# A change to a kernel

A Trainium2 kernel in raw Bass. Each change is traced through the code before it is run; then its result is given, and at the end why.

## The inputs

From the reference program:

~~~python
kernel_name = 'mk_xattn_ffn_d2_seqx_r8_f94c9b'
~~~

The reference program's inputs, by name, type and shape:

~~~text
x: float32 [128, 64, 128]
ctx_1024: float32 [128, 64, 128]
L0_xattn_Wq: float32 [128, 512]
L0_xattn_Wk: float32 [128, 512]
L0_xattn_Wv: float32 [128, 512]
L0_xattn_Wo: float32 [512, 128]
L0_xattn_bo: float32 [128]
L0_ffn_scale: float32 [128]
L0_ffn_gate_w: float32 [16, 128]
L0_ffn_gate_b: float32 [16]
L0_ffn_mlp1_w: float32 [16, 256, 128]
L0_ffn_mlp1_b: float32 [16, 256]
L0_ffn_mlp2_w: float32 [16, 128, 128]
L0_ffn_mlp2_b: float32 [16, 128]
L1_xattn_Wq: float32 [128, 128]
L1_xattn_Wk: float32 [128, 128]
L1_xattn_Wv: float32 [128, 128]
L1_xattn_Wo: float32 [128, 128]
L1_xattn_bo: float32 [128]
L1_ffn_choice: float32 [8, 128]
L1_ffn_W1: float32 [8, 128, 512]
L1_ffn_W2: float32 [8, 512, 128]
~~~

## The kernel

This version passes the check below. Parts that the changes do not touch are left out, as marked.

~~~python
from contextlib import ExitStack
import concourse.bass as bass
from concourse import mybir
F32 = mybir.dt.float32
F32R = mybir.dt.float32r
ALU = mybir.AluOpType
ACT = mybir.ActivationFunctionType
AX = mybir.AxisListType
P = 128
D = 128
SEQ = 64
TILE = 512
SUBS = TILE // P
ROWS = TILE // SEQ
H0, DH0 = 8, 64
H1, DH1 = 16, 8
E0, K0 = 16, 4
E1, K1, F1 = 8, 2, 512
C1 = F1 // P
EPS = 1e-5
ALPHA, LIMIT = 1.702, 7.0
LOW = -3.0e38
COST = dict(k0=640, v0=900, k1=880, v1=900, T=500, S0=900, PT0=500, PV0=900, gate=500, rT=900, rb=900,
            h0=640, y0=870, q1=880, S1=1800, PT1=1000, PV1=1500, oT=500, wo=900, h1=640, y1=870)
def attention_and_first_experts():
    steps = [("ctx_split", 0), ("ln_stats", 1), ("ln_apply", 1)]
    for j in range(H0):
        steps += [("k0", j), ("v0", j)]
        if j == 3:
            steps += [("T", 1)]
    for j in range(SUBS + 3):
        if 0 <= j - 2 < SUBS:
            steps += [("PT0", j - 2)]
        if j < SUBS:
            steps += [("S0", j), ("sub0", j)]
        if 0 <= j - 1 < SUBS:
            steps += [("norm0", j - 1)]
        if 0 <= j - 3 < SUBS:
            steps += [("PV0", j - 3)]
    steps += [("res0", 0), ("ln_stats", 2), ("k1", 0), ("ln_apply", 2), ("T", 2), ("gate", 0)]
    steps += [("route_a", 0), ("h0", 0), ("route_b", 0), ("h0", 1), ("route_c", 0), ("s0", 0), ("rT", 0),
              ("rb", 0)]
    for e in range(2, E0 + 3):
        if e < E0:
            steps += [("h0", e)]
        if e - 1 < E0:
            steps += [("s0", e - 1)]
        if e - 2 < E0:
            steps += [("y0", e - 2)]
        if 0 <= e - 3 < E0:
            steps += [("acc0", e - 3)]
    steps += [("ln_stats", 3), ("ln_apply", 3), ("v1", 0), ("v1", 1), ("T", 3), ("q1", 0)]
    for j in range(SUBS + 3):
        if 0 <= j - 2 < SUBS:
            steps += [("PT1", j - 2)]
        if j < SUBS:
            steps += [("S1", j), ("sub1", j)]
        if 0 <= j - 1 < SUBS:
            steps += [("norm1", j - 1)]
        if 0 <= j - 3 < SUBS:
            steps += [("PV1", j - 3)]
    steps += [("oT", 0), ("wo", 0), ("res1", 0), ("ln_stats", 4), ("ln_apply", 4), ("T", 4), ("gate", 1),
              ("route_a", 1), ("route_b", 1), ("route_c", 1)]
    return steps
def second_experts():
    steps = []
    for j in range(E1 * C1 + 2):
        if j < E1 * C1:
            steps += [("h1", j), ("s1", j)]
        if j >= 2:
            steps += [("y1", j - 2)]
            if (j - 2) % C1 == C1 - 1:
                steps += [("acc1", (j - 2) // C1)]
    return steps + [("store", 0)]
def woven(a, b, lead):
    total_a = sum(COST.get(n, 0) for n, _ in a) - lead
    total_b = sum(COST.get(n, 0) for n, _ in b)
    out, done_a, done_b, at = [], -lead, 0, 0
    for name, j in a:
        out.append(("A", name, j))
        done_a += COST.get(name, 0)
        while at < len(b) and done_b * total_a <= done_a * total_b and done_a > 0:
            out.append(("B", *b[at]))
            done_b += COST.get(b[at][0], 0)
            at += 1
    return out + [("B", *s) for s in b[at:]]
A_STEPS = attention_and_first_experts()
B_STEPS = second_experts()
WOVEN = woven(A_STEPS, B_STEPS, 4000)
def banks_of(name, j):
    if name in ("k0", "h0"):
        return [j % 2]
    if name in ("v0", "y0"):
        return [2 + j % 2]
    if name == "v1":
        return [1 + j]
    if name in ("k1", "q1", "gate", "oT"):
        return [0]
    if name in ("rT", "wo"):
        return [1]
    if name == "rb":
        return [2]
    if name == "T":
        return [4]
    if name == "S0":
        return [j % 2]
    if name == "PT0":
        return [2 + j % 2]
    if name == "S1":
        return [0, 1]
    if name == "PT1":
        return [2, 3]
    if name in ("PV0", "PV1"):
        return [4] if j == SUBS - 1 else []
    if name == "h1":
        return [5 + j % 2]
    if name == "y1":
        return [7] if j % C1 == C1 - 1 else []
    return []
ROUTE_STEPS, POOL_STEPS = 8, 9
USES = {b: [s for s in A_STEPS + B_STEPS if b in banks_of(*s)] for b in range(8)}
def use(bank, name, j, t):
    return t * len(USES[bank]) + USES[bank].index((name, j)) + 1
def xffn_kernel(nc, x, ctxT, wq0T, wk0T, wv0T, wo0, bo0, scale0, gw0T, gb0, w10T, b10, w20T, b20,
                wq1T, wk1T, wv1T, wo1T, bo1, gw1T, w11, w21, out):
    TILES = x.shape[0]
    with ExitStack() as ctx:
        def sb(name, shape, dt=F32):
            return ctx.enter_context(nc.sbuf_tensor(name, shape, dt))
        def sem(name):
            return ctx.enter_context(nc.semaphore(name))
# ... lines 132 to 139 left out
        w21_sb = sb("w21_sb", [P, E1 * C1, D])
# ... lines 141 to 144 left out
        gw0 = sb("gw0", [P, E0])
        gw1 = sb("gw1", [P, E1])
        b1c = sb("b1c", [P, E0])
        b2r = sb("b2r", [E0, D])
# ... lines 149 to 154 left out
        minus_half = sb("minus_half", [P, SUBS])
        ctx_t = sb("ctx_t", [P, TILE])
        op_hi = sb("op_hi", [P, TILE], F32R)
        op_lo = sb("op_lo", [P, TILE], F32R)
        in1_hi = sb("in1_hi", [P, TILE], F32R)
        in1_lo = sb("in1_lo", [P, TILE], F32R)
        x_in = sb("x_in", [P, SUBS, D])
        x1 = sb("x1", [P, SUBS, D])
        x3 = sb("x3", [P, SUBS, D])
        acc = sb("acc", [P, SUBS, D])
        z = sb("z", [P, SUBS, D])
        tz = sb("tz", [P, SUBS, D])
        zT = sb("zT", [P, TILE])
        kp = sb("kp", [P, H0, TILE])
        vp = sb("vp", [P, ROWS, TILE])
        Kb = sb("Kb", [P, H1, TILE])
        ex = sb("ex", [P, 2, 2 * TILE])
        pt = sb("pt", [P, 2, 2 * TILE])
        th1 = sb("th1", [P, 2, TILE])
        s1 = sb("s1", [P, 3, TILE])
        g0, th0, s0 = vp[:, 0:2, :], vp[:, 2:4, :], vp[:, 4:6, :]
        V1, qT, o1 = kp[:, 0:2, :], kp[:, 2, :], kp[:, 3, :]
        oT, kT = kp[:, 4, :], vp[:, 6, :]
        rT = vp[0:E0, 7, :]
        raw11, raw10 = Kb[:, 0:8, :], Kb[:, 8:12, :]
        st = sb("st", [P, SUBS, 6])
        mv = sb("mv", [P, SUBS, 2])
        ve = sb("ve", [P, SUBS])
        rstd = sb("rstd", [P, SUBS])
        ms = sb("ms", [P, SUBS])
        rt = sb("rt", [P, SUBS])
        mx = sb("mx", [P, 2, H1])
        sm = sb("sm", [P, 2, H1])
        ri = sb("ri", [P, 2, H1])
        gl0 = sb("gl0", [P, SUBS, E0 + 8 - K0])
        gl1 = sb("gl1", [P, SUBS, E1 + 8 - K1])
        m8 = sb("m8", [P, SUBS, 8])
        mt0 = sb("mt0", [P, SUBS, 8])
        mt1 = sb("mt1", [P, SUBS, 8])
        rep = sb("rep", [P, SUBS, E0 + 8])
        gd = sb("gd", [P, SUBS, E0])
        msk = sb("msk", [P, SUBS, E0])
        gs = sb("gs", [P, SUBS])
        gr = sb("gr", [P, SUBS])
        r0 = sb("r0", [P, SUBS, E0])
        r1 = sb("r1", [P, SUBS, E1])
        ps01 = ctx.enter_context(nc.psum_tensor("ps01", [P, 2, TILE], F32))
        ps23 = ctx.enter_context(nc.psum_tensor("ps23", [P, 2, TILE], F32))
        ps4 = ctx.enter_context(nc.psum_tensor("ps4", [P, TILE], F32))
        ps56 = ctx.enter_context(nc.psum_tensor("ps56", [P, 2, TILE], F32))
        ps7 = ctx.enter_context(nc.psum_tensor("ps7", [P, TILE], F32))
        BANK = [ps01[:, 0, :], ps01[:, 1, :], ps23[:, 0, :], ps23[:, 1, :], ps4[:, :],
                ps56[:, 0, :], ps56[:, 1, :], ps7[:, :]]
        full = [sem(f"full{b}") for b in range(8)]
        free = [sem(f"free{b}") for b in range(8)]
        loaded = {n: sem(f"loaded_{n}") for n in ("qk0", "vo0", "w1s", "w10", "w11", "small", "w20", "w21")}
        x_loaded, ctx_loaded, stored = sem("x_loaded"), sem("ctx_loaded"), sem("stored")
# ... lines 212 to 216 left out
        prep_a = sem("prep_a")
# ... lines 218 to 228 left out
        exp_done = sem("exp_done")
        sum_done = sem("sum_done")
        inv_done = sem("inv_done")
        prob_ready = sem("prob_ready")
# ... lines 233 to 239 left out
        th1_ready = sem("th1_ready")
        SOFT = 2 * SUBS
        def at_least(eng, s, value):
            if not isinstance(value, int) or value > 0:
                eng.wait_ge(s, value)
        def wait_full(eng, b, name, j, t):
            eng.wait_ge(full[b], use(b, name, j, t))
        def wait_emptied(eng, b, name, j, t):
            at_least(eng, free[b], use(b, name, j, t))
        def wait_free(eng, b, name, j, t):
            at_least(eng, free[b], use(b, name, j, t) - 1)
        def wait_apart(eng, s, value):
            eng.wait_ge(s, value)
            eng.sem_inc(waited_apart, 1)
        def first(t):
            return isinstance(t, int) and t == 0
        def one(t):
            return slice(t, t + 1) if isinstance(t, int) else bass.ds(t, 1)
        def tiles(eng, step):
            for name, j in A_STEPS:
                step(name, j, 0)
            for part, name, j in WOVEN:
                step(name, j, 1 if part == "A" else 0)
            with eng.Fori(1, TILES - 2) as i:
                for part, name, j in WOVEN:
                    step(name, j, i + 1 if part == "A" else i)
            for part, name, j in WOVEN:
                step(name, j, TILES - 1 if part == "A" else TILES - 2)
            for name, j in B_STEPS:
                step(name, j, TILES - 1)
        block = ctx.enter_context(nc.Block())
        @block.sync
        def _(sp):
            def load_tile(t):
                sp.dma_start(ctx_t[:, :], ctxT[one(t)].rearrange("o p n -> (o p) n")).then_inc(ctx_loaded, 16)
                sp.dma_start(x_in[:, :, :], x[one(t)].rearrange("o p s d -> (o p) s d")).then_inc(x_loaded, 16)
            sp.dma_start(ex[0:DH0, 0, :], wk0T).then_inc(loaded["qk0"], 16)
            sp.dma_start(ex[0:DH0, 1, :], wq0T).then_inc(loaded["qk0"], 16)
            sp.dma_start(pt[0:DH0, 0, :], wv0T).then_inc(loaded["vo0"], 16)
            sp.dma_start(pt[0:DH0, 1, :], wo0).then_inc(loaded["vo0"], 16)
# ... lines 280 to 290 left out
            sp.dma_start(w20[:, :, :], w20T).then_inc(loaded["w20"], 16)
            sp.dma_start(w21_sb[:, :, :], w21).then_inc(loaded["w21"], 16)
            def step(name, j, t):
                if name == "k1":
# ... lines 295 to 303 left out
                elif name == "store":
                    wait_emptied(sp, 7, "y1", E1 * C1 - 1, t)
                    sp.dma_start(out[one(t)].rearrange("o p s d -> (o p) s d"), acc[:, :, :]).then_inc(stored, 16)
            tiles(sp, step)
            sp.wait_ge(stored, 16 * TILES)
        @block.tensor
        def _(pe):
            def mm3(dst, l_hi, l_lo, r_hi, r_lo):
                pe.matmul(dst, l_hi, r_lo, start=True, stop=False)
                pe.matmul(dst, l_lo, r_hi, start=False, stop=False)
                return pe.matmul(dst, l_hi, r_hi, start=False, stop=True)
# ... lines 315 to 327 left out
            def step(name, j, t):
# ... lines 329 to 336 left out
                elif name == "v0":
                    b = 2 + j % 2
                    if first(t) and j == 0:
                        pe.wait_ge(prep_a, 2)
                    wait_free(pe, b, name, j, t)
                    row = ctx_t[:, SEQ * j:SEQ * j + SEQ]
                    pe.matmul(BANK[b][0:SEQ, :], row, Cw[:, 0, :, :], start=True, stop=True)
                    pe.matmul(BANK[b][SEQ:P, :], row, Cw[:, 1, :, :], start=True, stop=True).then_inc(full[b], 1)
                elif name == "k1":
                    if first(t):
# ... lines 347 to 349 left out
                elif name == "T":
                    pe.wait_ge(z_ready, 4 * t + j)
                    wait_free(pe, 4, name, j, t)
                    src = tz if j == 2 else z
                    for s in range(SUBS):
                        mm = pe.transpose(BANK[4][:, P * s:P * s + P], src[:, s, :], ident[:, :])
                    mm.then_inc(full[4], 1)
                elif name == "S0":
                    b = j % 2
                    if j == 0:
                        wait_emptied(pe, 4, "T", 1, t)
                        wait_emptied(pe, 1, "k0", H0 - 1, t)
                    wait_free(pe, b, name, j, t)
                    for r in range(2):
                        tok = slice(P * j + SEQ * r, P * j + SEQ * r + SEQ)
                        mm = pe.matmul(BANK[b][SEQ * r:SEQ * r + SEQ, :], zT[:, tok], kp[:, :, tok],
                                       start=True, stop=True)
                    mm.then_inc(full[b], 1)
                elif name == "PT0":
                    b = 2 + j % 2
                    pe.wait_ge(prob_ready, SOFT * t + j + 1)
                    wait_free(pe, b, name, j, t)
                    for i in range(H0 // 2):
                        mm = pe.transpose(BANK[b][:, P * i:P * i + P], ex[:, j % 2, P * i:P * i + P], ident[:, :])
                    mm.then_inc(full[b], 1)
                elif name == "PV0":
                    wait_emptied(pe, 2 + j % 2, "PT0", j, t)
                    if j == 0:
                        wait_free(pe, 4, name, SUBS - 1, t)
                    for i in range(H0 // 2):
                        for r in range(2):
                            mm = pe.matmul(BANK[4][SEQ * r:SEQ * r + SEQ, P * j:P * j + P],
                                           pt[:, j % 2, P * i + SEQ * r:P * i + SEQ * r + SEQ],
                                           vp[:, 2 * j + r, P * i:P * i + P],
                                           start=(i == 0), stop=(i == H0 // 2 - 1), skip_group_check=True)
                    if j == SUBS - 1:
                        mm.then_inc(full[4], 1)
                elif name == "gate":
                    wait_emptied(pe, 4, "T", 4 if j else 2, t)
                    wait_free(pe, 0, name, j, t)
                    if first(t) and j == 0:
                        pe.wait_ge(loaded["small"], 128)
                    n = E1 if j else E0
                    for s in range(SUBS):
                        mm = pe.matmul(BANK[0][:, n * s:n * s + n], zT[:, P * s:P * s + P],
                                       gw1[:, :] if j else gw0[:, :], start=True, stop=True, skip_group_check=True)
                    mm.then_inc(full[0], 1)
                elif name == "rT":
# ... lines 398 to 427 left out
                elif name == "v1":
                    wait_free(pe, 1 + j, name, j, t)
                    if first(t) and j == 0:
                        pe.wait_ge(prep_v, 4)
                    for n in range(ROWS // 2):
                        tok = slice(SEQ * (4 * j + n), SEQ * (4 * j + n) + SEQ)
                        for r in range(2):
                            mm = pe.matmul(BANK[1 + j][SEQ * r:SEQ * r + SEQ, P * n:P * n + P], ctx_t[:, tok],
                                           wv1[:, r, :], start=True, stop=True, skip_group_check=True)
                    mm.then_inc(full[1 + j], 1)
                elif name == "q1":
                    wait_emptied(pe, 4, "T", 3, t)
                    wait_free(pe, 0, name, j, t)
                    pe.matmul(BANK[0], wq1[:, :], zT[:, :], start=True, stop=True).then_inc(full[0], 1)
                elif name == "S1":
                    if j == 0:
                        wait_emptied(pe, 0, "q1", 0, t)
                        pe.wait_ge(banded, 16 * H1 * (t + 1))
                    for b in range(2):
                        wait_free(pe, b, name, j, t)
                        for r in range(2):
                            tok = slice(P * j + SEQ * r, P * j + SEQ * r + SEQ)
                            mm = pe.matmul(BANK[b][SEQ * r:SEQ * r + SEQ, :], qT[:, tok], Kb[:, 8 * b:8 * b + 8, tok],
                                           start=True, stop=True)
                        mm.then_inc(full[b], 1)
                elif name == "PT1":
                    pe.wait_ge(prob_ready, SOFT * t + SUBS + j + 1)
                    for b in (2, 3):
                        wait_free(pe, b, name, j, t)
                        for i in range(4):
                            col = P * (4 * (b - 2) + i)
                            mm = pe.transpose(BANK[b][:, P * i:P * i + P], ex[:, j % 2, col:col + P], ident[:, :])
                        mm.then_inc(full[b], 1)
                elif name == "PV1":
                    wait_emptied(pe, 3, "PT1", j, t)
                    if j == 0:
                        wait_free(pe, 4, name, SUBS - 1, t)
                    for i in range(H1 // 2):
                        for r in range(2):
                            row = 2 * j + r
                            col = P * (row % 4) + 16 * i
                            mm = pe.matmul(BANK[4][SEQ * r:SEQ * r + SEQ, P * j + 16 * i:P * j + 16 * i + 16],
                                           pt[:, j % 2, P * i + SEQ * r:P * i + SEQ * r + SEQ],
                                           V1[:, row // 4, col:col + 16], start=True, stop=True,
                                           skip_group_check=True)
                    if j == SUBS - 1:
                        mm.then_inc(full[4], 1)
                elif name == "oT":
                    wait_emptied(pe, 4, "PV1", SUBS - 1, t)
                    wait_free(pe, 0, name, j, t)
                    for s in range(SUBS):
                        mm = pe.transpose(BANK[0][:, P * s:P * s + P], o1[:, P * s:P * s + P], ident[:, :])
                    mm.then_inc(full[0], 1)
                elif name == "wo":
# ... lines 482 to 486 left out
                    mm.then_inc(full[1], 1)
                elif name == "h1":
                    b = 5 + j % 2
                    if j == 0:
                        pe.wait_ge(split_ready, 3 * t + 3)
                    wait_free(pe, b, name, j, t)
                    mm3(BANK[b], w11_hi[:, j, :], w11_lo[:, j, :], in1_hi[:, :], in1_lo[:, :]).then_inc(full[b], 1)
                elif name == "y1":
                    c = j % C1
                    wait_emptied(pe, 5 + j % 2, "h1", j, t)
                    if c == 0:
                        wait_free(pe, 7, name, j + C1 - 1, t)
                    if first(t) and j == 0:
                        pe.wait_ge(prep_a, 4)
                    for s in range(SUBS):
                        mm = pe.matmul(BANK[7][:, P * s:P * s + P], s1[:, j % 3, P * s:P * s + P], w21_sb[:, j, :],
                                       start=(c == 0 and s == 0), stop=(c == C1 - 1), skip_group_check=True)
                    if c == C1 - 1:
                        mm.then_inc(full[7], 1)
            tiles(pe, step)
        @block.scalar
        def _(act):
            act.wait_ge(prep_products, 1)
            act.activation(A_hi[:, :, :], ps01[:, :, :].rearrange("p a (b d) -> p (a b) d", d=D), ACT.Copy,
                           scale=DH0 ** -0.5).then_inc(prep_a, 1)
            act.wait_ge(prep_products, 2)
            act.activation(Cw[:, :, :, :], ps23[:, :, :].rearrange("p a (b d) -> p a b d", d=D),
                           ACT.Copy).then_inc(prep_a, 1)
            def copy_out(b, dst, name, j, t, **how):
                wait_full(act, b, name, j, t)
                act.activation(dst, BANK[b], ACT.Copy, **how).then_inc(free[b], 1)
            def step(name, j, t):
                if name == "k0":
                    copy_out(j % 2, kp[:, j, :], name, j, t)
                elif name == "v0":
                    copy_out(2 + j % 2, vp[:, j, :], name, j, t)
                elif name == "k1":
                    copy_out(0, kT, name, j, t)
                    if first(t):
                        act.wait_ge(loaded["w20"], 16)
                        act.activation(w20[:, :, :], w20[:, :, :], ACT.Copy,
                                       scale=(LIMIT + 1.0) / 2).then_inc(prep_a, 1)
                        act.wait_ge(loaded["w21"], 16)
                        act.activation(w21_sb[:, :, :], w21_sb[:, :, :], ACT.Copy, scale=0.5).then_inc(prep_a, 1)
                elif name == "T":
                    if j == 1:
                        at_least(act, split_ready, 3 * t)
                    copy_out(4, zT[:, :], name, j, t, **({"scale": scale_c[:, 0:1]} if j == 2 else {}))
                elif name in ("sub0", "sub1"):
                    n = j % 2
                    if name == "sub0":
                        wait_emptied(act, n, "S0", j, t)
                        e = ex[:, n, 0:TILE]
                    else:
                        wait_emptied(act, 1, "S1", j, t)
                        e = ex[:, n, :]
                    act.activation(e, e, ACT.Exp).then_inc(exp_done, 1)
                elif name == "PT0":
                    copy_out(2 + j % 2, pt[:, j % 2, 0:TILE], name, j, t)
                elif name == "PT1":
                    for b in (2, 3):
                        copy_out(b, pt[:, j % 2, TILE * (b - 2):TILE * (b - 1)], name, j, t)
                elif name == "route_b":
                    n = E1 if j else E0
                    act.wait_ge(route_step, ROUTE_STEPS * (2 * t + j) + 3)
                    act.activation(gd[:, :, 0:n], gd[:, :, 0:n], ACT.Exp).then_inc(gexp_done, 1)
                elif name == "rT":
                    wait_full(act, 1, name, j, t)
                    act.activation(rT, BANK[1][0:E0, :], ACT.Copy).then_inc(free[1], 1)
                elif name == "h0":
                    wait_emptied(act, j % 2, name, j, t)
                    act.activation(th0[:, j % 2, :], g0[:, j % 2, :], ACT.Tanh, scale=ALPHA / 2)\
                       .then_inc(th0_ready, 1)
                elif name == "v1":
                    copy_out(1 + j, V1[:, j, :], name, j, t)
                elif name == "q1":
                    copy_out(0, qT, name, j, t, scale=DH1 ** -0.5)
                elif name == "PV1" and j == SUBS - 1:
                    copy_out(4, o1, name, j, t)
                elif name == "oT":
                    copy_out(0, oT, name, j, t)
                elif name == "h1":
                    wait_full(act, 5 + j % 2, name, j, t)
                    act.activation(th1[:, j % 2, :], BANK[5 + j % 2], ACT.Tanh, scale=0.5).then_inc(th1_ready, 1)
            tiles(act, step)
        @block.vector
        def _(dve):
            dve.wait_ge(prep_a, 1)
            dve.scalar_tensor_tensor(out=A_lo[:, :, :], in0=ps01[:, :, :].rearrange("p a (b d) -> p (a b) d", d=D),
                                     scalar=DH0 ** -0.5, in1=A_hi[:, :, :].bitcast(F32), op0=ALU.mult,
                                     op1=ALU.subtract).then_inc(prep_v, 1)
            def softmax_shift(b, heads, e, name, j, t, n):
                wait_full(dve, b, name, j, t)
                s = BANK[b].rearrange("p (h m) -> p h m", h=8)
                m = mx[:, j % 2, 8 * (b if heads == H1 else 0):][:, 0:8]
                dve.tensor_reduce(m, s, AX.X, ALU.max).then_inc(max_done, 1)
                dve.wait_ge(max_done, n)
                dve.tensor_tensor(e.rearrange("p (h m) -> p h m", h=8), s,
                                  m.unsqueeze(2).to_broadcast([P, 8, SEQ]), ALU.subtract).then_inc(free[b], 1)
            def step(name, j, t):
                if name == "ln_stats":
                    src = x_in if j == 1 else x1 if j < 4 else x3
                    if j == 1:
                        dve.wait_ge(x_loaded, 16 * t + 16)
                    elif j == 2:
                        wait_emptied(dve, 4, "PV0", SUBS - 1, t)
                    elif j == 3:
                        wait_emptied(dve, 3, "y0", E0 - 1, t)
                    else:
                        wait_emptied(dve, 1, "wo", 0, t)
                    for s in range(SUBS):
# ... lines 598 to 603 left out
                elif name == "ln_apply":
# ... lines 605 to 608 left out
                    for s in range(SUBS):
                        ins = dve.tensor_scalar(z[:, s, :], src[:, s, :], mv[:, s, 0:1], rstd[:, s:s + 1],
                                                ALU.subtract, ALU.mult)
                    if j == 2:
                        for s in range(SUBS):
                            ins = dve.tensor_scalar(tz[:, s, :], src[:, s, :], mv[:, s, 0:1], rt[:, s:s + 1],
                                                    ALU.subtract, ALU.mult)
                    ins.then_inc(z_ready, 1)
                    if first(t) and j == 1:
                        dve.wait_ge(loaded["w11"], 16)
                        raw = raw11.rearrange("p a (b f) -> p (a b) f", f=P)
# ... lines 620 to 624 left out
                        for r in range(2):
                            pairs = wv1[:, r, :].rearrange("p (i r d) -> p i r d", r=2, d=DH1)
                            ins = dve.memset(pairs[:, :, 1 - r, :], 0.0)
                        ins.then_inc(prep_v, 1)
                elif name == "sub0":
                    softmax_shift(j % 2, H0, ex[:, j % 2, 0:TILE], "S0", j, t, 3 * SUBS * t + j + 1)
                elif name == "sub1":
                    for b in range(2):
                        softmax_shift(b, H1, ex[:, j % 2, TILE * b:TILE * b + TILE], "S1", j, t,
                                      3 * SUBS * t + SUBS + 2 * j + b + 1)
                elif name in ("norm0", "norm1"):
                    h, k = (H0, j) if name == "norm0" else (H1, SUBS + j)
                    n = SOFT * t + k + 1
                    dve.wait_ge(exp_done, n)
                    dve.tensor_reduce(sm[:, j % 2, 0:h], ex[:, j % 2, 0:SEQ * h].rearrange("p (h m) -> p h m", h=h),
                                      AX.X, ALU.add).then_inc(sum_done, 1)
                    dve.wait_ge(sum_done, n)
                    dve.reciprocal(ri[:, j % 2, 0:h], sm[:, j % 2, 0:h]).then_inc(inv_done, 1)
                elif name == "res0":
                    wait_full(dve, 4, "PV0", SUBS - 1, t)
                    dve.wait_ge(bias_added, 2 * t + 1)
                    flat = x1[:, :, :].rearrange("p s d -> p (s d)")
                    dve.tensor_tensor(flat, BANK[4], flat, ALU.add).then_inc(free[4], 1)
                elif name == "res1":
                    wait_full(dve, 1, "wo", 0, t)
                    dve.wait_ge(bias_added, 2 * t + 2)
                    flat = x3[:, :, :].rearrange("p s d -> p (s d)")
                    dve.tensor_tensor(flat, BANK[1], flat, ALU.add).then_inc(free[1], 1)
                elif name == "rb":
                    wait_full(dve, 2, name, j, t)
                    dve.wait_ge(x1z_ready, t + 1)
                    flat = x1[:, :, :].rearrange("p s d -> p (s d)")
                    dve.tensor_tensor(flat, BANK[2], flat, ALU.add).then_inc(free[2], 1)
                elif name == "route_a":
                    n, k, gl, mt = (E1, K1, gl1, mt1) if j else (E0, K0, gl0, mt0)
                    r = ROUTE_STEPS * (2 * t + j)
                    wait_full(dve, 0, "gate", j, t)
                    got = BANK[0][:, 0:SUBS * n].rearrange("p (s e) -> p s e", s=SUBS)
                    if j:
                        dve.tensor_copy(gl[:, :, 0:n], got).then_inc(free[0], 1)
                    else:
                        dve.tensor_tensor(gl[:, :, 0:n], got, gb0_b[:, :].unsqueeze(1).to_broadcast([P, SUBS, n]),
                                          ALU.add).then_inc(free[0], 1)
                    dve.wait_ge(consts, 1)
                    wait_emptied(dve, 0, "gate", j, t)
                    for s in range(SUBS):
                        ins = dve.max(m8[:, s, :], gl[:, s, 0:n])
# ... lines 672 to 687 left out
                elif name == "route_c":
# ... lines 689 to 691 left out
                    dve.wait_ge(route_step, r + 5)
                    dve.tensor_tensor(msk[:, :, 0:n], gd[:, :, 0:n], msk[:, :, 0:n], ALU.mult).then_inc(route_step, 1)
                    if not j:
                        dve.wait_ge(route_step, r + 6)
                    dve.tensor_reduce(gs[:, :], (gd if j else msk)[:, :, 0:n], AX.X, ALU.add).then_inc(route_step, 1)
                    dve.wait_ge(route_step, r + 7)
                    dve.reciprocal(gr[:, :], gs[:, :]).then_inc(route_step, 1)
                    dve.wait_ge(route_step, r + 8)
                    dve.tensor_tensor(rr[:, :, :], msk[:, :, 0:n], gr[:, :].unsqueeze(2).to_broadcast([P, SUBS, n]),
                                      ALU.mult).then_inc(route_ready, 1)
                elif name == "h0":
                    b = j % 2
# ... lines 704 to 706 left out
                    dve.tensor_scalar(g0[:, b, :], BANK[b], b1c[:, j:j + 1], LIMIT, ALU.add,
                                      ALU.min).then_inc(free[b], 1)
                elif name == "s0":
                    if j >= 2:
                        wait_full(dve, 2 + j % 2, "y0", j - 2, t)
                    dve.wait_ge(th0_ready, E0 * t + j + 1)
                    dve.scalar_tensor_tensor(out=s0[:, j % 2, :], in0=th0[:, j % 2, :], scalar=1.0,
                                             in1=g0[:, j % 2, :], op0=ALU.add, op1=ALU.mult).then_inc(s0_ready, 1)
                elif name == "acc0":
                    b = 2 + j % 2
                    if j:
                        wait_emptied(dve, 5 - b, "y0", j - 1, t)
                    else:
                        wait_emptied(dve, 2, "rb", 0, t)
                        dve.wait_ge(route_ready, 2 * t + 1)
                    wait_full(dve, b, "y0", j, t)
                    for s in range(SUBS):
                        ins = dve.scalar_tensor_tensor(out=x1[:, s, :], in0=BANK[b][:, P * s:P * s + P],
                                                       scalar=r0[:, s, j:j + 1], in1=x1[:, s, :],
                                                       op0=ALU.mult, op1=ALU.add)
                    ins.then_inc(free[b], 1)
                elif name == "s1":
                    b = 5 + j % 2
                    dve.wait_ge(th1_ready, E1 * C1 * t + j + 1)
                    dve.scalar_tensor_tensor(out=s1[:, j % 3, :], in0=th1[:, j % 2, :], scalar=1.0, in1=BANK[b],
                                             op0=ALU.add, op1=ALU.mult).then_inc(free[b], 1)
                elif name == "acc1":
                    last = C1 * j + C1 - 1
                    if j:
                        wait_emptied(dve, 7, "y1", last - C1, t)
                    else:
                        dve.wait_ge(route_ready, 2 * t + 2)
                        at_least(dve, stored, 16 * t)
                    wait_full(dve, 7, "y1", last, t)
                    for s in range(SUBS):
                        ins = dve.scalar_tensor_tensor(out=acc[:, s, :], in0=BANK[7][:, P * s:P * s + P],
                                                       scalar=r1[:, s, j:j + 1], in1=(acc if j else x3)[:, s, :],
                                                       op0=ALU.mult, op1=ALU.add)
                    ins.then_inc(free[7], 1)
            tiles(dve, step)
        @block.gpsimd
        def _(pool):
            pool.memset(ident[:, :], 0.0)
            pool.memset(eps_c[:, :], EPS)
            pool.memset(minus_half[:, :], -0.5)
            for gl, mt, n, k in ((gl0, mt0, E0, K0), (gl1, mt1, E1, K1)):
                pool.memset(gl[:, :, n:n + 8 - k], LOW)
                pool.memset(mt[:, :, k:8], LOW)
# ... lines 755 to 758 left out
            def split(hi, lo, src, n):
                pool.sem_inc(waited_apart, 1)
                pool.tensor_copy(hi[:, :], src).then_inc(hi_done, 1)
                pool.wait_ge(hi_done, n)
                pool.tensor_tensor(lo[:, :], src, hi[:, :].bitcast(F32), ALU.subtract).then_inc(split_ready, 1)
            def step(name, j, t):
# ... lines 765 to 768 left out
                elif name == "ln_stats":
# ... lines 770 to 776 left out
                    else:
                        pool.tensor_tensor(rstd[:, :], ve[:, :], minus_half[:, :], ALU.pow).then_inc(pool_step, 1)
                        pool.wait_ge(pool_step, base + 2)
                        pool.tensor_tensor(ms[:, :], var, rstd[:, :], ALU.mult).then_inc(pool_step, 1)
                        pool.wait_ge(pool_step, base + 3)
                        pool.tensor_tensor(ms[:, :], ms[:, :], rstd[:, :], ALU.mult).then_inc(pool_step, 1)
                        pool.wait_ge(pool_step, base + 4)
                        pool.tensor_tensor(ms[:, :], ms[:, :], eps_c[:, :], ALU.add).then_inc(pool_step, 1)
                        pool.wait_ge(pool_step, base + 5)
                        pool.tensor_tensor(ms[:, :], ms[:, :], minus_half[:, :], ALU.pow).then_inc(pool_step, 1)
                        pool.wait_ge(pool_step, base + 6)
                        pool.tensor_tensor(rt[:, :], ms[:, :], rstd[:, :], ALU.mult).then_inc(rstd_ready, 1)
                    if j in (1, 3):
                        src, dst, bo = (x_in, x1, bo0_b) if j == 1 else (x1, x3, bo1_b)
                        if first(t) and j == 1:
                            pool.wait_ge(loaded["small"], 128)
                        pool.tensor_tensor(dst[:, :, :], src[:, :, :], bo[:, :].unsqueeze(1).to_broadcast([P, SUBS, D]),
                                           ALU.add).then_inc(bias_added, 1)
                    if first(t) and j == 1:
                        pool.wait_ge(loaded["w10"], 16)
                        raw = raw10.rearrange("p a (b i) -> p (a b) i", i=P)
                        pool.tensor_copy(w10_hi[:, :, :], raw).then_inc(prep_g, 1)
                        pool.wait_ge(prep_g, 1)
                        pool.tensor_tensor(w10_lo[:, :, :], raw, w10_hi[:, :, :].bitcast(F32),
                                           ALU.subtract).then_inc(prep_g, 1)
                        pool.wait_ge(prep_g, 2)
                        pool.wait_ge(prep_v, 3)
                        pool.memset(Kb[:, :, :], 0.0).then_inc(prep_g, 1)
                elif name == "ln_apply" and j == 2:
                    pool.wait_ge(z_ready, 4 * t + 2)
                    pool.tensor_tensor(x1[:, :, :], x1[:, :, :], z[:, :, :], ALU.add).then_inc(x1z_ready, 1)
                elif name == "T" and j in (2, 4):
                    wait_emptied(pool, 4, name, j, t)
                    if j == 2:
                        split(op_hi, op_lo, zT[:, :], 3 * t + 2)
                    else:
                        at_least(pool, full[6], use(6, "h1", E1 * C1 - 1, t - 1))
                        split(in1_hi, in1_lo, zT[:, :], 3 * t + 3)
                elif name in ("norm0", "norm1"):
                    h, k = (H0, j) if name == "norm0" else (H1, SUBS + j)
                    e = ex[:, j % 2, 0:SEQ * h].rearrange("p (h m) -> p h m", h=h)
                    pool.wait_ge(inv_done, SOFT * t + k + 1)
                    pool.tensor_tensor(e, e, ri[:, j % 2, 0:h].unsqueeze(2).to_broadcast([P, h, SEQ]),
                                       ALU.mult).then_inc(prob_ready, 1)
            tiles(pool, step)
_OUT = [((16, 128, 4, 128), "float32")]
def kernel(**inputs):
    import numpy as _np
    import concourse.bacc as _bacc
    from concourse import mybir as _mybir
    from concourse.bass_utils import run_bass_kernel_spmd as _run
    v = {k: _np.asarray(a) for k, a in inputs.items()}
    B, S, Dm = v["x"].shape
    T = B * S // TILE
    def heads_first(w):
        return w.T.reshape(H0, DH0, Dm).transpose(1, 0, 2).reshape(DH0, H0 * Dm)
    laid = {
        "x": v["x"].reshape(T, SUBS, P, Dm).transpose(0, 2, 1, 3),
        "ctxT": v["ctx_1024"].reshape(T, TILE, Dm).transpose(0, 2, 1),
        "wq0T": heads_first(v["L0_xattn_Wq"]),
        "wk0T": heads_first(v["L0_xattn_Wk"]),
        "wv0T": heads_first(v["L0_xattn_Wv"]),
        "wo0": v["L0_xattn_Wo"].reshape(H0, DH0, Dm).transpose(1, 0, 2).reshape(DH0, H0 * Dm),
        "bo0": v["L0_xattn_bo"].reshape(1, Dm),
        "scale0": v["L0_ffn_scale"].reshape(Dm, 1),
        "gw0T": v["L0_ffn_gate_w"].T,
        "gb0": v["L0_ffn_gate_b"].reshape(1, E0),
        "w10T": v["L0_ffn_mlp1_w"][:, ::2, :].transpose(2, 0, 1).reshape(Dm, 4, TILE),
        "b10": v["L0_ffn_mlp1_b"][:, ::2].T,
        "w20T": v["L0_ffn_mlp2_w"].transpose(2, 0, 1),
# ... lines 847 to 858 left out
    for name, a in laid.items():
        a = _np.ascontiguousarray(a)
        arrays[f"in_{name}_dram"] = a
        args.append(nc.dram_tensor(f"in_{name}_dram", a.shape, _mybir.dt.from_np(a.dtype), kind="ExternalInput").ap())
    for i, (shape, dtype) in enumerate(_OUT):
        dt = _mybir.dt.from_np(_np.dtype(dtype))
        args.append(nc.dram_tensor(f"out_{i}_dram", shape, dt, kind="ExternalOutput").ap())
# ... lines 866 to 869 left out
~~~

## The check

Each version is built for the chip and then run in the instruction-level simulator with its race detector on. The run must end, and the outputs must be finite and agree with the reference within bounds. A version can fail by a data race, a semaphore race, a deadlock, NaN or inf, wrong values, a read of memory that it has not written, or a refusal by the build. The simulator fills memory that was never written with NaN and refuses most reads of bytes that still belong to an earlier tile.

## Change 1, to the kernel above

~~~diff
--- before.py
+++ after.py
@@ -22,6 +22,8 @@
 LOW = -3.0e38
 COST = dict(k0=640, v0=900, k1=880, v1=900, T=500, S0=900, PT0=500, PV0=900, gate=500, rT=900, rb=900,
             h0=640, y0=870, q1=880, S1=1800, PT1=1000, PV1=1500, oT=500, wo=900, h1=640, y1=870)
+FILL = dict(ln_stats=2000, ln_apply=1000, T=1500, sub0=300, sub1=1000, gate=800, route_a=800, route_b=500,
+            route_c=500)
 def attention_and_first_experts():
     steps = [("ctx_split", 0), ("ln_stats", 1), ("ln_apply", 1)]
     for j in range(H0):
@@ -64,29 +66,31 @@
     return steps
 def second_experts():
     steps = []
-    for j in range(E1 * C1 + 2):
+    for j in range(E1 * C1 + 3):
         if j < E1 * C1:
-            steps += [("h1", j), ("s1", j)]
-        if j >= 2:
-            steps += [("y1", j - 2)]
-            if (j - 2) % C1 == C1 - 1:
-                steps += [("acc1", (j - 2) // C1)]
+            steps += [("h1", j)]
+        if 0 <= j - 1 < E1 * C1:
+            steps += [("s1", j - 1)]
+        if 0 <= j - 3 < E1 * C1:
+            steps += [("y1", j - 3)]
+            if (j - 3) % C1 == C1 - 1:
+                steps += [("acc1", (j - 3) // C1)]
     return steps + [("store", 0)]
-def woven(a, b, lead):
-    total_a = sum(COST.get(n, 0) for n, _ in a) - lead
-    total_b = sum(COST.get(n, 0) for n, _ in b)
-    out, done_a, done_b, at = [], -lead, 0, 0
+def woven(a, b):
+    spare = sum(COST.get(n, 0) for n, _ in b) - sum(FILL.get(n, 0) for n, _ in a)
+    share = spare / sum(COST.get(n, 0) for n, _ in a)
+    out, turn, at = [], 0.0, 0
     for name, j in a:
         out.append(("A", name, j))
-        done_a += COST.get(name, 0)
-        while at < len(b) and done_b * total_a <= done_a * total_b and done_a > 0:
+        turn += FILL.get(name, 0) + share * COST.get(name, 0)
+        while at < len(b) and (turn >= COST.get(b[at][0], 0) > 0 or (COST.get(b[at][0], 0) == 0 and turn > 0)):
             out.append(("B", *b[at]))
-            done_b += COST.get(b[at][0], 0)
+            turn -= COST.get(b[at][0], 0)
             at += 1
     return out + [("B", *s) for s in b[at:]]
 A_STEPS = attention_and_first_experts()
 B_STEPS = second_experts()
-WOVEN = woven(A_STEPS, B_STEPS, 4000)
+WOVEN = woven(A_STEPS, B_STEPS)
 def banks_of(name, j):
     if name in ("k0", "h0"):
         return [j % 2]
@@ -185,7 +189,8 @@
         rt = sb("rt", [P, SUBS])
         mx = sb("mx", [P, 2, H1])
         sm = sb("sm", [P, 2, H1])
-        ri = sb("ri", [P, 2, H1])
+        ri = sb("ri", [P, 2, H0])
+        ri1 = sb("ri1", [P, SUBS, H1])
         gl0 = sb("gl0", [P, SUBS, E0 + 8 - K0])
         gl1 = sb("gl1", [P, SUBS, E1 + 8 - K1])
         m8 = sb("m8", [P, SUBS, 8])
@@ -367,7 +372,7 @@
                     mm.then_inc(full[b], 1)
                 elif name == "PT0":
                     b = 2 + j % 2
-                    pe.wait_ge(prob_ready, SOFT * t + j + 1)
+                    pe.wait_ge(prob_ready, SUBS * t + j + 1)
                     wait_free(pe, b, name, j, t)
                     for i in range(H0 // 2):
                         mm = pe.transpose(BANK[b][:, P * i:P * i + P], ex[:, j % 2, P * i:P * i + P], ident[:, :])
@@ -451,7 +456,7 @@
                                            start=True, stop=True)
                         mm.then_inc(full[b], 1)
                 elif name == "PT1":
-                    pe.wait_ge(prob_ready, SOFT * t + SUBS + j + 1)
+                    pe.wait_ge(exp_done, SOFT * t + SUBS + j + 1)
                     for b in (2, 3):
                         wait_free(pe, b, name, j, t)
                         for i in range(4):
@@ -561,8 +566,6 @@
                     copy_out(1 + j, V1[:, j, :], name, j, t)
                 elif name == "q1":
                     copy_out(0, qT, name, j, t, scale=DH1 ** -0.5)
-                elif name == "PV1" and j == SUBS - 1:
-                    copy_out(4, o1, name, j, t)
                 elif name == "oT":
                     copy_out(0, oT, name, j, t)
                 elif name == "h1":
@@ -639,7 +642,15 @@
                     dve.tensor_reduce(sm[:, j % 2, 0:h], ex[:, j % 2, 0:SEQ * h].rearrange("p (h m) -> p h m", h=h),
                                       AX.X, ALU.add).then_inc(sum_done, 1)
                     dve.wait_ge(sum_done, n)
-                    dve.reciprocal(ri[:, j % 2, 0:h], sm[:, j % 2, 0:h]).then_inc(inv_done, 1)
+                    inv = ri[:, j % 2, :] if name == "norm0" else ri1[:, j, :]
+                    dve.reciprocal(inv, sm[:, j % 2, 0:h]).then_inc(inv_done, 1)
+                elif name == "PV1" and j == SUBS - 1:
+                    wait_full(dve, 4, name, j, t)
+                    dve.wait_ge(inv_done, SOFT * t + SOFT)
+                    dve.tensor_tensor(o1.rearrange("p (s d) -> p s d", d=DH1),
+                                      BANK[4].rearrange("p (s d) -> p s d", d=DH1),
+                                      ri1[:, :, :].rearrange("p s h -> p (s h)").unsqueeze(2)
+                                      .to_broadcast([P, SUBS * H1, DH1]), ALU.mult).then_inc(free[4], 1)
                 elif name == "res0":
                     wait_full(dve, 4, "PV0", SUBS - 1, t)
                     dve.wait_ge(bias_added, 2 * t + 1)
@@ -812,11 +823,10 @@
                     else:
                         at_least(pool, full[6], use(6, "h1", E1 * C1 - 1, t - 1))
                         split(in1_hi, in1_lo, zT[:, :], 3 * t + 3)
-                elif name in ("norm0", "norm1"):
-                    h, k = (H0, j) if name == "norm0" else (H1, SUBS + j)
-                    e = ex[:, j % 2, 0:SEQ * h].rearrange("p (h m) -> p h m", h=h)
-                    pool.wait_ge(inv_done, SOFT * t + k + 1)
-                    pool.tensor_tensor(e, e, ri[:, j % 2, 0:h].unsqueeze(2).to_broadcast([P, h, SEQ]),
+                elif name == "norm0":
+                    e = ex[:, j % 2, 0:TILE].rearrange("p (h m) -> p h m", h=H0)
+                    pool.wait_ge(inv_done, SOFT * t + j + 1)
+                    pool.tensor_tensor(e, e, ri[:, j % 2, :].unsqueeze(2).to_broadcast([P, H0, SEQ]),
                                        ALU.mult).then_inc(prob_ready, 1)
             tiles(pool, step)
 _OUT = [((16, 128, 4, 128), "float32")]
~~~

### Trace

1. The diff, in order.
 - `FILL` is new: a second cost table.
 - `second_experts` has a longer loop. It now emits `h1(j)`, `s1(j-1)`, `y1(j-3)` and `acc1`, touching banks 5, 6, 7, `th1` (2 slots) and `s1` (3 slots).
 - `woven` has a new placement rule and no lead, so every engine's order of B steps among A steps changes.
 - `ri` shrinks to `[P, 2, H0]`, and `ri1` `[P, SUBS, H1]` is new.
 - `PT0` waits `prob_ready` at `SUBS * t + j + 1`.
 - `PT1` waits `exp_done`, not `prob_ready`.
 - The bank 4 copy of `PV1` leaves ScalarE.
 - `norm1` writes `ri1`, and VectorE empties bank 4 into `o1` with a multiply.
 - The Pool multiply stays only for `norm0`.

2. B order, first trips. Trips 0 to 3 give h1(0); h1(1), s1(0); h1(2), s1(1); h1(3), s1(2), y1(0). Trip 4 gives h1(4), s1(3), y1(1). Trip 34 gives y1(31), acc1(7), and then store follows. Each step occurs once per tile, so `USES[5]`, `USES[6]` and `USES[7]` keep the same length and order.

3. Can banks 5 and 6 or `th1` collide? h1(j) waits for `free` of its bank, raised by s1(j-2). That step was emitted in trip j-1, before h1(j), so no cycle forms. ScalarE writes `th1[:, j % 2, :]` only after `full` of h1(j), hence after s1(j-2) has read that slot. Bank 5 or 6 is read by VectorE only after `th1_ready`, so after the ScalarE read. Closed.

4. Are three slots of `s1` enough? The writer is `dve.scalar_tensor_tensor(out=s1[:, j % 3, :] ...)`, whose only wait is `dve.wait_ge(th1_ready, E1 * C1 * t + j + 1)`. The reader is y1, with `s1[:, j % 3, P * s:P * s + P]` as stationary operand. s1(3) overwrites slot 0, which y1(0) reads. `th1_ready` at 4 means that ScalarE finished h1(3), whose wait is `full` of h1(3). In the old order trip 2 held y1(0) and trip 3 held h1(3). Matmuls complete in program order, as the Trainium skill states on its TensorE page, so `full` of h1(3) implied that y1(0) was over. In the new order h1(3) opens trip 3 and y1(0) closes it. `full` of h1(3) therefore says nothing about y1(0).

5. Does an interposed A step supply that order in the first woven pass? The sum of B's costs is 32*640 + 32*870 = 48320. `FILL` over A gives 8000 + 4000 + 6000 + 1200 + 4000 + 1600 + 1600 + 1000 + 1000 = 28400. The spare is 19920 and A's cost is 72640, so `share` is about 0.274.
 - `ctx_split` leaves turn 0.
 - `ln_stats` 1 adds 2000: h1(0), h1(1), s1(0), h1(2), s1(1) go out, leaving 80.
 - `ln_apply` 1 adds 1000: h1(3) and s1(2) go out, leaving 440.
 - k0(0) gives 615, v0(0) 862, k0(1) 1038: y1(0) goes out, leaving 168.
 - v0(1) gives 414, k0(2) 590, v0(2) 837: h1(4) and s1(3) go out.
 Between y1(0) and s1(3) lie only v0(1), k0(2), v0(2) and h1(4), none with a VectorE branch, so VectorE performs no wait there. s1(3)'s `th1_ready` value comes from h1(3), before y1(0) on TensorE.

6. Could y1(0)'s own waits close it? `wait_emptied(pe, 5 + j % 2, "h1", j, t)` orders s1(0) before y1(0); it does not hold back s1(3). h1(3)'s bank wait is on s1(1), again earlier. y1(0) at t = 0 also waits `prep_a` at 4, which s1(3) does not. The final `B_STEPS` run has no A step at all: s1(3) against y1(0), and s1(4) against y1(1), are loose there too. `acc1` waits bank 7 only after y1(3), y1(7) and so on. The suspicion stands: a VectorE write and a TensorE read of the same SBUF slot are unordered.

7. Does the new weave move B past an A step that overwrites its inputs? Before `route_c` 1 the accumulated turn is at most 48320 - 500 = 47820, while y1(31) needs the full 48320. So acc1(7) of tile t lands after `route_c` 1 of tile t+1. It reads `r1[:, s, 7:8]`. The line that binds `rr` is left out, but `route_ready` at `2 * t + 2` is acc1's guard for `r1`, so `route_c` 1 is its evident writer. Expert 7 would then take the next tile's weight.

8. Can the late h1(31) deadlock? It falls after T(4) in the list. Pool waits `full[6]` of h1(31) in its T(4) step; h1(31) needs bank 6 from s1(29) on VectorE. Gate 1 waits for ScalarE's copy, and `route_a` to `route_c` print no wait on Pool's split. TensorE reaches h1(31) without Pool's T(4) step. No cycle in the printed lines.

9. Second softmax: `PT1(j)` waits `exp_done` at 8t + 4 + j + 1, and ScalarE raises it once per sub step, 8 per tile. The count matches. Slot reuse of `ex`: S1(j+2) follows PT1(j) on TensorE and sub1(j+2) waits for its `full`, so the transposes are done. norm1(j) reads `ex` on VectorE itself, and sub1's `max_done` wait lies between. `prob_ready` is now raised 4 times per tile, matching `SUBS * t + j + 1`.

10. `ri1`: all four j are written before `inv_done` reaches 8t + 8, which the multiply awaits. Shapes: `o1` and `BANK[4]` as [128, 64, 8], `ri1` broadcast [128, 64, 8]; column 128j + 8h matches s = j, h. One PSUM input, one SBUF input, fp32 SBUF output: legal on VectorE. `free[4]` is still raised once, and oT waits for it.

11. Forecast. The unordered `s1` slot holds on the first woven pass and does not depend on left-out lines. It is met in tile 0, before the `r1` overwrite of step 7 could show. The race detector is expected to report s1(3) against y1(0) or a sibling pair.

Verdict before the run: it fails with a data race (chance of passing: 3 in 100).

### Result

The version failed with a data race.

~~~text
RaceCondition: Single-core race (core 0)
WRITE(s1) without proper synchronization with prior op READ(s1) which is PE instruction #415, but this WRITE is only synchronized with PE instructions through #406.
Prior Instruction I-760 :  PE Matmult wait:S[prep_a]>=4 out=[dt.float32@ps7_set:[[512, 128], [1, 128]]] in=[dt.float32@w21_sb_set:[[4096, 128], [1, 128]], dt.float32@s1_set:[[1536, 128], [1, 128]]] start_tensor_calc=True stop_tensor_calc=False tile_size=(128, 128) tile_position=(0, 0) 
Current Instruction I-5184 : DVE TensorScalarPtr wait:S[th1_ready]>=4 out=[dt.float32@s1_set:[[1536, 128], [1, 512]]] in=[dt.float32@th1_set+512:[[1024, 128], [1, 512]], 1, dt.float32@ps56_set+512:[[1024, 128], [1, 512]]] op0=AluOpType.add reverse0=False op1=AluOpType.mult reverse1=False apply_transpose=False is_tensor_scalar_addr=False is_scalar_tensor_tensor=True is_tensor_tensor_scan=False negate_second_output=False  update:S[free6]++1
~~~

## Trying a fix

Step 4 found it: I-5184 writes `s1` slot 0 after `th1_ready` 4, covering PE only through #406, while y1(0)'s read is #415. A repair must put y1(j-3) before h1(j). Step 7's `r1` overwrite is likely too, so `route_c` 1 must follow acc1(7).

~~~diff
--- before.py
+++ after.py
@@ -68,12 +68,12 @@
     steps = []
     for j in range(E1 * C1 + 3):
+        if 0 <= j - 3 < E1 * C1:
+            steps += [("y1", j - 3)]
+            if (j - 3) % C1 == C1 - 1:
+                steps += [("acc1", (j - 3) // C1)]
         if j < E1 * C1:
             steps += [("h1", j)]
         if 0 <= j - 1 < E1 * C1:
             steps += [("s1", j - 1)]
-        if 0 <= j - 3 < E1 * C1:
-            steps += [("y1", j - 3)]
-            if (j - 3) % C1 == C1 - 1:
-                steps += [("acc1", (j - 3) // C1)]
     return steps + [("store", 0)]
 def woven(a, b):
@@ -81,5 +81,5 @@
     share = spare / sum(COST.get(n, 0) for n, _ in a)
     out, turn, at = [], 0.0, 0
-    for name, j in a:
+    for name, j in a[:-1]:
         out.append(("A", name, j))
         turn += FILL.get(name, 0) + share * COST.get(name, 0)
@@ -88,5 +88,5 @@
             turn -= COST.get(b[at][0], 0)
             at += 1
-    return out + [("B", *s) for s in b[at:]]
+    return out + [("B", *s) for s in b[at:]] + [("A", *a[-1])]
 A_STEPS = attention_and_first_experts()
 B_STEPS = second_experts()
~~~

`full` of h1(j) now implies that y1(j-3) is over, so `th1_ready` guards all three `s1` slots, also across tiles, with no SBUF added. Every acc1 of tile t precedes `route_c` 1 of tile t+1, the last A step. No new wait is added, and acc1(7) needs nothing from that `route_c`. The main risk is a hidden fault in left-out lines around the second softmax or Pool's late split. Chance of passing: 83 in 100.

The patched version passed the check.

The run confirms the patched order on the simulator, not on a chip. The patch cures the slot race. It returns TensorE's h1/y1 order to the one before the change and keeps s1 a trip later; on VectorE `acc1(7)` now comes before `route_c` 1, not after it. "must put y1(j-3) before h1(j)" is too strong: a fourth slot of `s1`, given room, would serve. The `route_c` hunk rests on the left-out `rr` and was not tested alone.

## Why change 1 failed

The rule that decides the case is the one on the Trainium skill's architecture page: engines run independently unless a semaphore orders them. In the kernel before the change three slots sufficed, because `y1(j-3)` was issued ahead of `h1(j)` and matmuls complete in order. A chip can be harmed, since `y1(0)` may multiply `s1(3)`'s data; not run there.

The trace in hindsight. The forecast was right. Step 4 decided it, step 5 placed both instructions in the first woven pass, and its sums recount to 48320, 28400, 19920 and 72640. Step 1 says too much with "every engine's order": the printed branches of Pool hold no B step.

Step 7 rests on the left-out binding of `rr`. The failing run stopped before its fault could show. The patched version excludes that order: `a[:-1]` holds `route_c` 1 back until all B steps are out. The failing run does not settle step 8, and step 6's other pair, `s1(4)` against `y1(1)`, is not named by the message; the patched order covers that pair too.

To carry over. When a consumer is issued one trip later in a software pipeline, check each ring buffer whose slot is protected only by in-order completion on the reader's engine. Find the last instruction of that engine that the overwriting engine's waits cover, and whether the old slot's last reader is that instruction or comes before it.
